# A change to a kernel

A Trainium2 kernel in Tile for eight cores. Each change is traced through the code before it is run; then its result is given, and at the end why.

## The reference

~~~python
import numpy as np
import jax
import jax.numpy as jnp
def _softmax(x, axis=-1):
    return jax.nn.softmax(x, axis=axis)
def _gelu(x):
    return jax.nn.gelu(x, approximate=True)
def _silu(x):
    return jax.nn.silu(x)
def _sigmoid(x):
    return jax.nn.sigmoid(x)
def _layernorm(x, axis=-1, eps=1e-05):
    m = jnp.mean(x, axis=axis, keepdims=True)
    v = jnp.var(x, axis=axis, keepdims=True)
    return (x - m) / jnp.sqrt(v + eps)
def _scatter_add(tgt, idx, src, axis=0):
    return tgt.at[idx].add(src)
def _segment_sum(src, seg, n):
    return jax.ops.segment_sum(src, seg, n)
kernel_name = 'mk_adj_resnorm_d1_adj_r2_853fbe'
def setup_float32(seed: int=0):
    np.random.seed(seed)
    _w = jnp.asarray
    def _rec_inputs():
        import jax
        import jax.numpy as jnp
        _gk = jax.random.key(0)
        x = -0.000929 + 1 * jax.random.normal(jax.random.fold_in(_gk, 1), (8192, 64), jnp.float32)
        _a = jax.random.bernoulli(jax.random.fold_in(_gk, 2), 0.00195312, (8192, 8192))
        _a = jnp.logical_or(_a, jnp.swapaxes(_a, -1, -2))
        _a = jnp.logical_or(_a, jnp.eye(8192, dtype=bool))
        _af = _a.astype(jnp.float32)
        _af = _af * jax.random.uniform(jax.random.fold_in(_gk, 3), (8192, 8192), jnp.float32, 0.05, 1)
        adj = _af
        return (x, adj)
    x, adj = _rec_inputs()
    def _L0_gnn_setup():
        import jax, jax.numpy as jnp
        import numpy as np
        P_DROP = 0.1
        key = jax.random.key(0)
        k1, k2, k3 = jax.random.split(key, 3)
        N, D = (8192, 64)
        x = jax.random.normal(k1, (N, D), dtype=jnp.float32)
        adj = jax.random.uniform(k2, (N, N), dtype=jnp.float32)
        u = jax.random.uniform(k3, (N, D), dtype=jnp.float32)
        return {'x': x, 'adj': adj, 'u': u}
    _L0_gnn_all = _L0_gnn_setup()
    _L0_gnn_in = {k: v for k, v in _L0_gnn_all.items() if k in ('u',)}
    del _L0_gnn_all
    return {'x': x, 'adj': adj, 'L0_gnn_u': _L0_gnn_in['u']}
def reference_float32(x, adj, L0_gnn_u):
    import jax
    import jax.numpy as jnp
    def _L0_gnn_ref(x, adj, u):
        import jax, jax.numpy as jnp
        import numpy as np
        P_DROP = 0.1
        keep = (u >= P_DROP).astype(x.dtype)
        x_drop = x * keep / (1.0 - P_DROP)
        return jnp.matmul(adj, x_drop)
    x = _layernorm(x + _L0_gnn_ref(x, adj, L0_gnn_u), axis=-1)
    return x
_drawn_inputs = setup_float32
def setup_float32(seed=0):
    import zlib
    import numpy as np
    out = dict(_drawn_inputs(seed))
    spreads = {}
    factors = {}
    for name, (base, spread) in spreads.items():
        noise = np.random.default_rng([zlib.crc32(name.encode()), seed]).standard_normal(out[name].shape)
        drawn = base * np.exp(spread * noise) if base else spread * noise
        out[name] = jnp.asarray(drawn.astype(out[name].dtype))
    for name, factor in factors.items():
        out[name] = (out[name] * factor).astype(out[name].dtype)
    return out
def setup_inputs():
    return {k: jnp.asarray(v).astype(jnp.bfloat16) for k, v in setup_float32(0).items()}
def reference(**inputs):
    out = reference_float32(**{k: v.astype(jnp.float32) for k, v in inputs.items()})
    return jax.tree.map(lambda v: v.astype(jnp.bfloat16), out)
~~~

## The kernel

This version passes the check below.

~~~python
import concourse.bass as bass
import concourse.tile as tile
from concourse import mybir
from concourse.libnrt import PhysicalAddress, get_dma_mask_from_physical, logical_to_physical_core_id
from concourse.masks import make_identity
BF = mybir.dt.bfloat16
F32 = mybir.dt.float32
ALU = mybir.AluOpType
ACT = mybir.ActivationFunctionType
N, D, P, R = 8192, 64, 128, 8
ROWS = N // R
CH = ROWS // P
HV, C = 2, 4
C7 = CH - 1
Q = P // C
H = P // 2
GB = 8
GW = GB * 256
NG = N // GW
NB = N // 256
TAIL = (8, 6, 4, 4, 4, 4, 2)
LAST = "T0 M-1 T1 M0 T2 T3 M1 M2 M3 T4 T5 T6 M4 M5 M6".split()
AHEAD = 6
EARLY = 2
KEEP = 0.9
KEEP_PARTS = (0.8984375, 0.00156402587890625, -1.5273690223693848e-06)
ALL = [list(range(8))]
def input_shard_spec():
    s = ("core_a", "core_b", "hbm")
    return {"adj": (s, None), "x": (s, None), "L0_gnn_u": (s, None)}
def spread(cc, arm, src, dst, sem):
    rank = arm.logical % R
    me = logical_to_physical_core_id(arm.logical, arm.node_id_4, trn_type="TRN2")
    routes = []
    for r in range(R):
        to = logical_to_physical_core_id(arm.logical - rank + r, arm.node_id_4, trn_type="TRN2")
        mask = get_dma_mask_from_physical(me, to)
        routes.append((bin(mask).count("1"), r, to, mask))
    free = 0xFFFF
    transfers = []
    for _, r, to, mask in sorted(routes):
        mine = [e for e in range(16) if mask & free & 1 << e][-2:]
        use = sum(1 << e for e in mine)
        free &= ~use
        pa = PhysicalAddress.from_phys(to)
        transfers.append(bass.RemoteDMATransfer(dma_engine_mask=use, src=src, dst=bass.Dst(dst[:, rank, :], rid=pa.rid, pnc=pa.pnc, write_sem=sem.sem)))
    cc.remote_dma_fused(transfers)
def kernel(tc, ins, outs):
    nc = tc.nc
    x, adj, u, out = ins["x"], ins["adj"], ins["L0_gnn_u"], outs[0]
    adjlo = adj[0:C * P, :].rearrange("(p c) k -> c p k", c=C)
    adjhi = adj[C * P:, :].rearrange("(k q j) n -> k j q n", k=C, j=C)
    with (
        tc.tile_pool(name="const", bufs=1) as const,
        tc.tile_pool(name="adj", bufs=16) as apool,
        tc.tile_pool(name="adjT", bufs=AHEAD + 2) as tpool,
        tc.tile_pool(name="small", bufs=4) as small,
        tc.tile_pool(name="pst", bufs=3, space=bass.MemoryType.PSUM) as pst,
        tc.tile_pool(name="pso", bufs=2, space=bass.MemoryType.PSUM) as pso,
    ):
        xs = const.tile([P, HV, C * D], BF, name="xs")
        us = const.tile([P, HV, C * D], BF, name="us")
        xm = const.tile([P, CH * D], BF, name="xm")
        xk = const.tile([P, R, CH * D], BF, name="xk")
        ahead = [apool.tile([P, GW], BF, name="a") for _ in range(EARLY + 1)]
        nc.sync.dma_start(out=ahead[0][:], in_=adjlo[0, :, 0:GW])
        nc.sync.dma_start(out=xs[:], in_=x.rearrange("(h p c) d -> p h (c d)", h=HV, c=C))
        nc.scalar.dma_start(out=us[:], in_=u.rearrange("(h p c) d -> p h (c d)", h=HV, c=C))
        xo = xs[:].rearrange("p h (c d) -> p (h c) d", d=D)
        nc.vector.scalar_tensor_tensor(out=xm[:], in0=us[:].rearrange("p h f -> p (h f)"), scalar=0.1, in1=xs[:].rearrange("p h f -> p (h f)"), op0=ALU.is_ge, op1=ALU.mult)
        eye = const.tile([P, P], F32, name="eye")
        make_identity(nc, eye[:])
        ident = const.tile([P, H], F32, name="ident")
        nc.vector.tensor_copy(ident[0:H, :], eye[0:H, 0:H])
        nc.vector.tensor_copy(ident[H:P, :], eye[H:P, H:P])
        diag = const.tile([P, 3, P], BF, name="diag")
        for k, part in enumerate(KEEP_PARTS):
            nc.vector.tensor_scalar(out=diag[:, k, :], in0=eye[:], scalar1=part, scalar2=None, op0=ALU.mult)
        for i in range(1, EARLY):
            nc.sync.dma_start(out=ahead[i][:], in_=adjlo[0, :, i * GW:(i + 1) * GW])
        with tc.collective(replica_groups=ALL, shared_outs=[xk[:]], sems=1) as cc:
            (recv,) = cc.sems
            for arm in tc.SwitchCoreId([mybir.EngineType.Pool]):
                spread(cc, arm, xm[:], xk, recv)
            nc.gpsimd.memset(ahead[EARLY][:, 0:1], 0.0)
            cc.wait_inc(recv, 16, acquire=[xk[:]])
        xkb = xk[:].rearrange("p r (b e d) -> p (r b) e d", b=4, e=2)
        pick = const.tile([P, C, C, 3, P], BF, name="pick")
        nc.gpsimd.memset(pick[:], 0.0)
        for k in range(C):
            for j in range(C):
                nc.gpsimd.tensor_copy(pick[:, k, j, :, j * Q:(j + 1) * Q], diag[:, :, k * Q:(k + 1) * Q])
        mine = const.tile([P, CH * D], BF, name="mine")
        NEAR = R // 2
        sides = (slice(0, NEAR), slice(NEAR, R))
        low = [const.tile([P, NEAR, C * D], BF, name=f"low{g}") for g in range(2)]
        high = [const.tile([C7 * Q - C * Q, NEAR, C * D], BF, name=f"high{g}") for g in range(2)]
        last = const.tile([Q, R, C * D], BF, name="last")
        outr = out.rearrange("(r n) d -> r n d", r=R)
        outlo = outr[:, 0:C * P, :].rearrange("r (p c) d -> p r (c d)", c=C)
        outhi = outr[:, C * P:C7 * P, :].rearrange("r (m j) d -> m r (j d)", j=C)
        outlast = outr[:, C7 * P:, :].rearrange("r (q j) d -> q r (j d)", j=C)
        outown = outr[0, C7 * P:, :].rearrange("(q j) d -> j q d", j=C)
        eps = const.tile([P, 1], F32, name="eps")
        nc.vector.memset(eps[:], 1e-5 * KEEP * KEEP)
        po = {}
        ts = {}
        groups = []
        for c in range(CH):
            b0 = 0
            for nb in (GB,) * NG if c < CH - 1 else TAIL:
                groups.append((c, b0, nb))
                b0 += nb
        def load(i):
            c, b0, nb = groups[i]
            if i < EARLY:
                return ahead[i]
            a = ahead[i] if i == EARLY else apool.tile([P, GW], BF, name="a")
            rows = adjlo[c] if c < C else adjhi[c - C]
            nc.sync.dma_start(out=a[:, :nb * 256], in_=rows[..., b0 * 256:(b0 + nb) * 256])
            return a
        def transposes(i, a):
            a32 = a[:].bitcast(F32).rearrange("k (q p b) -> k q b p", p=P, b=2)
            nb = groups[i][2]
            step = nb
            ts[i] = []
            for h in range(0, nb, step):
                t = tpool.tile([P, GB, 2, H], F32, name="t")
                ts[i].append((h, step, t))
                pt = [pst.tile([P, GB, H], F32, name=f"pt{r}") for r in range(2)]
                for b in range(step):
                    for r in range(2):
                        nc.tensor.transpose(pt[r][:, b, :], a32[r * H:(r + 1) * H, (h + b) // 2, (h + b) % 2, :], ident[r * H:(r + 1) * H, :])
                nc.vector.tensor_copy(t[:, :step, 0, :], pt[0][:, :step, :])
                nc.scalar.copy(t[:, :step, 1, :], pt[1][:, :step, :])
        def start(c):
            po[c] = pso.tile([P, D], F32, name="po")
            if c < C:
                terms = [(diag[:, k, :], xo[:, c, :]) for k in range(3)]
            else:
                terms = [(pick[:, c - C, j, k, :], xo[:, C + j, :]) for k in range(3) for j in range(C)]
            for n, (l, r) in enumerate(terms):
                nc.tensor.matmul(po[c][:], l, r, start=(n == 0), stop=False)
        def matmuls(i):
            c, b0, nb = groups[i]
            if i == 0:
                start(0)
            if b0 == GB and c + 1 < CH:
                start(c + 1)
            for h, step, t in ts.pop(i):
                tb = t[:].bitcast(BF).rearrange("p g r (i e) -> p g e (r i)", e=2)
                for b in range(step):
                    for e in range(2):
                        k = b0 + h + b
                        nc.tensor.matmul(po[c][:], tb[:, b, e, :], xkb[:, k, e, :], start=False, stop=(k == NB - 1 and e == 1))
            if b0 + nb == NB:
                finish(c)
        def finish(c):
            st = small.tile([P, 6], F32, name="st")
            mv = small.tile([P, 2], F32, name="mv")
            d = small.tile([P, D], F32, name="d")
            sd = small.tile([P, 1], F32, name="sd")
            rs = small.tile([P, 1], F32, name="rs")
            nc.vector.bn_stats(st[:], po[c][:])
            nc.vector.bn_aggr(mv[:], st[:])
            nc.scalar.activation(sd[:], mv[:, 1:2], ACT.Sqrt, bias=eps[:], scale=1.0)
            nc.vector.tensor_scalar(out=d[:], in0=po[c][:], scalar1=mv[:, 0:1], scalar2=None, op0=ALU.subtract)
            nc.vector.reciprocal(rs[:], sd[:])
            nc.vector.tensor_scalar(out=mine[:, c * D:(c + 1) * D], in0=d[:], scalar1=rs[:], scalar2=None, op0=ALU.mult)
        first = len(groups) - len(TAIL)
        with tc.manual_schedule(engines={mybir.EngineType.PE}):
            done = 0
            for i in range(first):
                transposes(i, load(i))
                upto = min(i, (i + 1 - AHEAD) * 3 // 2)
                while done < upto:
                    matmuls(done)
                    done += 1
            for op in LAST:
                i = first + int(op[1:])
                if op[0] == "T":
                    transposes(i, load(i))
                else:
                    matmuls(i)
        shared = [t[:] for t in low + high] + [last[:]]
        with tc.collective(replica_groups=ALL, shared_outs=shared, sems=3) as cc:
            for arm in tc.SwitchCoreId([mybir.EngineType.Pool, mybir.EngineType.SP, mybir.EngineType.Activation]):
                node, rank = arm.node_id_4, arm.logical % R
                src = logical_to_physical_core_id(arm.logical, node, trn_type="TRN2")
                dst = logical_to_physical_core_id(arm.logical - rank, node, trn_type="TRN2")
                mask = get_dma_mask_from_physical(src, dst)
                keep = sum(1 << e for e in [e for e in range(16) if mask >> e & 1][-8:])
                pa = PhysicalAddress.from_phys(dst)
                side, slot = rank // NEAR, rank % NEAR
                def rows(c, to):
                    return [(mine[j * Q:(j + 1) * Q, c * D:(c + 1) * D], to[:, j * D:(j + 1) * D]) for j in range(C)]
                def send(moves, sem):
                    cc.remote_dma_fused([bass.RemoteDMATransfer(dma_engine_mask=keep, pieces=[
                        ([a], [bass.Dst(b, rid=pa.rid, pnc=pa.pnc, write_sem=sem.sem)]) for a, b in moves])])
                moves = [(mine[:, 0:C * D], low[side][:, slot, :])]
                for k in range(C - 1):
                    moves += rows(C + k, high[side][k * Q:(k + 1) * Q, slot, :])
                send(moves, cc.sems[side])
                if rank:
                    send(rows(C7, last[:, rank, :]), cc.sems[2])
                else:
                    for g in range(2):
                        cc.wait_inc(cc.sems[g], 8 * NEAR, acquire=[low[g][:], high[g][:]])
                        nc.sync.dma_start(out=outlo[:, sides[g], :], in_=low[g][:])
                        nc.sync.dma_start(out=outhi[:, sides[g], :], in_=high[g][:])
                    nc.scalar.dma_start(out=outown, in_=mine[:, C7 * D:])
                    cc.wait_inc(cc.sems[2], 8 * (R - 1), acquire=[last[:]])
                    nc.sync.dma_start(out=outlast[:, 1:R, :], in_=last[:, 1:R, :])
~~~

## The check

Each version is built for the chip and then run in the instruction-level simulator with its race detector on. The run must end, and the outputs must be finite and agree with the reference within bounds. A version can fail by a data race, a semaphore race, a deadlock, NaN or inf, wrong values, a read of memory that it has not written, or a refusal by the build. The simulator fills memory that was never written with NaN and refuses most reads of bytes that still belong to an earlier tile. Tile gives a tile its slot at its first write; tiles of one tag take their slots in the order in which the code first writes them, while other ready work may be reordered; a deadlock over slots is found when the kernel is built.

## Change 1, to the kernel above

~~~diff
--- before.py
+++ after.py
@@ -160,13 +160,20 @@
             mv = small.tile([P, 2], F32, name="mv")
             d = small.tile([P, D], F32, name="d")
             sd = small.tile([P, 1], F32, name="sd")
+            shift = small.tile([P, 1], F32, name="shift")
             rs = small.tile([P, 1], F32, name="rs")
             nc.vector.bn_stats(st[:], po[c][:])
             nc.vector.bn_aggr(mv[:], st[:])
             nc.scalar.activation(sd[:], mv[:, 1:2], ACT.Sqrt, bias=eps[:], scale=1.0)
-            nc.vector.tensor_scalar(out=d[:], in0=po[c][:], scalar1=mv[:, 0:1], scalar2=None, op0=ALU.subtract)
-            nc.vector.reciprocal(rs[:], sd[:])
-            nc.vector.tensor_scalar(out=mine[:, c * D:(c + 1) * D], in0=d[:], scalar1=rs[:], scalar2=None, op0=ALU.mult)
+            to = mine[:, c * D:(c + 1) * D]
+            if c < C7:
+                nc.vector.reciprocal(rs[:], sd[:])
+                nc.gpsimd.scalar_tensor_tensor(out=shift[:], in0=mv[:, 0:1], scalar=-1.0, in1=rs[:], op0=ALU.mult, op1=ALU.mult)
+                nc.scalar.activation(to, po[c][:], ACT.Identity, bias=shift[:], scale=rs[:])
+            else:
+                nc.vector.tensor_scalar(out=d[:], in0=po[c][:], scalar1=mv[:, 0:1], scalar2=None, op0=ALU.subtract)
+                nc.vector.reciprocal(rs[:], sd[:])
+                nc.vector.tensor_scalar(out=to, in0=d[:], scalar1=rs[:], scalar2=None, op0=ALU.mult)
         first = len(groups) - len(TAIL)
         with tc.manual_schedule(engines={mybir.EngineType.PE}):
             done = 0
~~~

### Trace

1. The diff has one file and one region, `finish(c)`.
   - Hunk line 1 adds `shift = small.tile([P, 1], F32, name="shift")`: a new tag in pool `small` (bufs=4), 4 bytes per partition of data per slot.
   - It removes the unconditional DVE subtract, reciprocal and scale, and names `to = mine[:, c*D:(c+1)*D]`.
   - For `c < C7` (c = 0..6) it adds a DVE reciprocal, a Pool `scalar_tensor_tensor` into `shift`, and an ACT `Identity` from `po[c]` (PSUM) into `mine` (SBUF, bf16).
   - For c = 7 the old three DVE instructions stay. No semaphore, bank count, loop or index changes.

2. Space. The new tag has one element per partition and four slots. Even at the padded slot size of 32 bytes per partition it is 128 bytes. PSUM is untouched: `pt0` and `pt1` are [P, 8, 64] F32, so 2 KiB each, times bufs=3 gives 6 banks. `po` takes 2 more, total 8 of 8, as before.

3. Tiles that are not written. Does `d` for c = 0..6, or `shift` for c = 7, hold a slot with nothing to release it? A slot is given at first write, and these have no write, so neither takes one. `d` is first written at c = 7; `shift` is first written at c = 0..6, with c = 4 reusing the slot of c = 0. That slot's last reader is the `Identity` of c = 0, which depends on nothing from c = 4. No cycle arises.

4. Producers of every new operand, at c = 0. `bn_stats` writes `st`, and `bn_aggr` writes both columns of `mv`. ACT's `Sqrt` reads `mv[:, 1:2]` and `eps` and writes `sd`. `reciprocal` writes `rs` from `sd`. Pool reads `mv[:, 0:1]` and `rs`, and writes `shift`. ACT then reads `po[0]`, `shift` and `rs`. Each is written in full, all 128 partitions, under the same name earlier in the same call. No NaN fill is reached.

5. Is the Pool instruction legal in memory terms? `mv`, `rs` and `shift` come from `small`, an SBUF pool, so the rule that GpSimd cannot touch PSUM is kept. That is why `po[c]` is left to ACT. Both inputs and output start at partition 0, are F32 and [P, 1]; the scalar is an immediate. The keyword form matches the `xm` call on DVE. Elementwise multiplication is work the GPSIMD reference assigns to that engine as possible but slow. The Trainium skill does not say that this exact opcode is refused on Pool, nor that it is accepted; a small risk of a build refusal remains there.

6. Is the ACT instruction legal? The Trainium skill's ScalarE page states that an ACTIVATE computes `func(scale * in + bias)`, with scale and bias as immediates or [128,1] pointer operands. `rs` and `shift` are exactly that, both F32. ACT may read PSUM fp32 and write SBUF bf16. `Identity` is a cheap filler that sits in every set, so it needs no set other than the one holding `Sqrt`.

7. The algebra. Before: (po − mean) · rs. After: rs · po + (−1 · mean) · rs. In `scalar_tensor_tensor`, op0 applies the scalar to `in0`, giving −mean, and op1 multiplies by `in1`, giving −mean·rs. The sign is right. Is there cancellation? The arithmetic is fp32 with one rounding in the affine. A mean of a few standard deviations would cost only a few fp32 ulps, far below the bf16 rounding of `mine`. `KEEP` scaling is unchanged, because `eps` and `po` are scaled as before.

8. Ordering between engines. The chain ACT `Sqrt` → DVE `reciprocal` → Pool → ACT `Identity` crosses four edges. Each is a plain read of a tile written by another engine, which Tile orders with semaphores. Within Pool, core k serves partitions 16k..16k+15, and `shift` is produced for those same partitions; its inputs come from DVE, not from another Pool instruction. The warning about stale bytes across Q7 cores is therefore not met.

9. PSUM banks. `po[c]` is now read by DVE (`bn_stats`) and by ACT (`Identity`). Could they overlap in one bank? ACT needs `shift`, which descends from `bn_stats` through data, so DVE's read is finished. The last matmul precedes `bn_stats`. At c = 2, `start(2)` runs at `b0 == GB` of chunk 1 and needs the slot of `po[0]`; it waits for the `Identity` of c = 0, the new last reader.

10. Can that wait close a cycle? PE's order is written by hand: `finish(0)` is issued after `matmuls(3)`, and `start(2)` comes with `matmuls(5)`. The `Identity` of c = 0 depends only on matmuls up to group 3. ACT's FIFO also carries `nc.scalar.copy(t[:, :step, 1, :], ...)` for transposes ahead. Those copies wait on transposes, and a transpose that PE places after `start(2)` would block ACT only if ACT had its copy before the `Identity`. The code writes `finish(0)` earlier, and a copy is scheduled only once its transpose is, which PE's order puts after `start(2)`, itself after the `Identity`. No cycle. In the tail, `finish(6)` occurs at M-1, whose ACT and Pool work is written before `M6`.

11. Pool's neighbours. Before the loop Pool handles the first collective and `pick`; the `matmuls` need `xkb` and, for c ≥ 4, `pick`, so `shift` adds no backward dependence. After the loop Pool sends `mine`. The columns 0..6 now have ACT as writer and column 7 DVE; the sends read `mine` as a tracked tile, so both writers are waited on. `outown` reads column 7 only, still written by DVE. The remote counts, 8·NEAR = 32 and 8·7 = 56, are unaltered.

12. Weighing. No race, cycle, unwritten read or value error follows from the printed lines. The riskiest new access is the ACT read of `po[c]` beside the reuse of its bank, closed by the dependence through `shift` and by `start` waiting on the slot. The residual doubt is the build's view of the Pool opcode. The forecast is a pass.

Verdict before the run: it passes the check (chance of passing: 77 in 100).

### Result

The version was refused by the build.

~~~text
ValueError: I-966: Engine Pool is invalid for TensorScalarPtr instruction. Must be DVE. A scalar_tensor_tensor runs only on the Vector engine (DVE), and the compiler refuses the program. Use nc.vector.scalar_tensor_tensor
~~~

## Trying a fix

The build refuses one instruction before anything runs. In `finish`, the branch `if c < C7` issues `nc.gpsimd.scalar_tensor_tensor(out=shift[:], ...)`, the only `scalar_tensor_tensor` given to Pool; the other one, which writes `xm`, is on `nc.vector`. The message says that this call becomes a TensorScalarPtr instruction, for which Pool is invalid and DVE is required. Step 5 of the trace left just this opcode open. The change's own line sets the fault off, at the first `finish(0)`. One repair is to compute -mean * rs on an engine that accepts the instruction. Moving that one call to DVE keeps its operands and single instruction, and keeps the wide `Identity` pass on ACT; another Pool form would need its own legality shown.

~~~diff
--- before.py
+++ after.py
@@ -169,5 +169,5 @@
             if c < C7:
                 nc.vector.reciprocal(rs[:], sd[:])
-                nc.gpsimd.scalar_tensor_tensor(out=shift[:], in0=mv[:, 0:1], scalar=-1.0, in1=rs[:], op0=ALU.mult, op1=ALU.mult)
+                nc.vector.scalar_tensor_tensor(out=shift[:], in0=mv[:, 0:1], scalar=-1.0, in1=rs[:], op0=ALU.mult, op1=ALU.mult)
                 nc.scalar.activation(to, po[c][:], ACT.Identity, bias=shift[:], scale=rs[:])
             else:
~~~

DVE accepts this opcode, as the `xm` call already shows with an immediate scalar. `mv`, `rs` and `shift` all start at partition 0, and Tile orders the read of `rs` after `reciprocal` and the `Identity` after `shift`. Slots, banks and remote counts stay as they were. What remains is a second fault hidden by the refusal, in the ACT read of `po[c]` or its slot release; both follow from earlier matmuls only, so a pass is expected. Chance of passing: 92 in 100.

The patched version passed the check.

The run confirms that the refusal is gone and that the rest of the change passes; it was not run on a chip. The patch cures the fault for the check. It gives up computing `shift` on Pool, while `Identity` stays on ACT. The forecast's "both follow from earlier matmuls only" is false of the `Identity` read: it also waits for `shift` and `rs`, made by DVE after ACT's `Sqrt`. No other printed call needs mending.

## Why change 1 failed

The rule is the compiler's and comes from the message: the pair of engine and operation decides, whatever the shapes or memory of the operands. Before the change, `finish` kept its subtract, reciprocal and scale on `nc.vector`, and the one `scalar_tensor_tensor`, for `xm`, was on `nc.vector` too, so nothing broke the rule.

On a chip. The build refuses this version, so no program exists and nothing reaches a chip.

The trace in hindsight. Step 5 went wrong. It tested memory, dtype and shape, found no rule for the operation on Pool, and counted that as "a small risk". It leaned on "The keyword form matches the `xm` call on DVE", but that call shows the form legal on `nc.vector` only. In the printed kernel the compute calls written on `nc.gpsimd` are `memset` and `tensor_copy`, so the new pair of engine and operation had no precedent there. That points to the risk; the refusal itself is a rule of the compiler.

Step 12 named the doubt and still forecast a pass, which was wrong. Step 8 miscounts: the chain that it writes, ACT `Sqrt` to DVE `reciprocal` to Pool to ACT `Identity`, crosses three edges, not four; its conclusion does not rest on the count. Step 4 says that each operand is written earlier in the same call, but `po[0]` is written by the matmuls before `finish(0)` and `eps` by a `memset` before the loop; both are still written in full before they are read.

Step 10 holds. `GW` is 8 × 256 = 2048, so `NG` is 4, groups 0 to 3 are chunk 0, `finish(0)` comes at the end of `matmuls(3)`, and `matmuls(5)` is the group of chunk 1 with `b0 == GB`. The patched version keeps that order, with `shift` made on DVE, and passed.

To carry over. When a change puts an operation on another engine, check that the operation itself is allowed there, not only the memory and shapes of its operands: `scalar_tensor_tensor` is accepted on the Vector engine only.
